# Two-layer gated convolutional sequence network with coefficient-word traces

A Trainium2 kernel in Tile, and a series of changes to it. Each change is traced through the code, then its result is given.

The kernel passes eight units, four per layer, through stages for statistics, normalisation, coefficients, squared features, two depthwise convolutions, skip steps, word traces and gating. `Plan` records every engine call, or each run of calls under `together`, as a group and gives it edges to the earlier groups whose data or PSUM bank it touches. `schedule` then models times, takes ready groups greedily with the tiles of each tag opened in the order of `ORDER`, and `issue` emits the calls sorted by modelled start. Matmuls work mostly on 64-row halves into eight PSUM banks, the scalar and vector engines evacuate these, and `X` stays in SBUF. Tile supplies the semaphores for the order that is emitted.

## The inputs

The reference program's inputs, by name, type and shape:

~~~text
x: float32 [8, 32, 32, 64]
L0_conv_W_curv: float32 [64, 64]
L0_conv_b_curv: float32 [64]
L0_conv_fn_gamma: float32 [64]
L0_conv_fn_beta: float32 [64]
L0_conv_W_det: float32 [64, 64]
L0_conv_b_det: float32 [64]
L0_conv_dw1: float32 [3, 3, 1, 64]
L0_conv_dw2: float32 [3, 3, 1, 64]
L0_conv_bn_gamma: float32 [64]
L0_conv_bn_beta: float32 [64]
L0_conv_W_coeff: float32 [128, 4]
L0_conv_b_coeff: float32 [4]
L0_conv_generators: float32 [4, 64, 64]
L0_conv_W_geo: float32 [384, 64]
L0_conv_b_geo: float32 [64]
L0_conv_W_hol: float32 [3, 64]
L0_conv_b_hol: float32 [64]
L0_conv_W_gate: float32 [64, 64]
L0_conv_b_gate: float32 [64]
L0_conv_layer_scale: float32 [64]
L1_conv_W_curv: float32 [64, 64]
L1_conv_b_curv: float32 [64]
L1_conv_fn_gamma: float32 [64]
L1_conv_fn_beta: float32 [64]
L1_conv_W_det: float32 [64, 64]
L1_conv_b_det: float32 [64]
L1_conv_dw1: float32 [3, 3, 1, 64]
L1_conv_dw2: float32 [3, 3, 1, 64]
L1_conv_bn_gamma: float32 [64]
L1_conv_bn_beta: float32 [64]
L1_conv_W_coeff: float32 [128, 4]
L1_conv_b_coeff: float32 [4]
L1_conv_generators: float32 [4, 64, 64]
L1_conv_W_geo: float32 [384, 64]
L1_conv_b_geo: float32 [64]
L1_conv_W_hol: float32 [3, 64]
L1_conv_b_hol: float32 [64]
L1_conv_W_gate: float32 [64, 64]
L1_conv_b_gate: float32 [64]
L1_conv_layer_scale: float32 [64]
~~~

## The kernel

This version passes the check below. Parts that the changes do not touch are left out, as marked.

~~~python
from contextlib import ExitStack, contextmanager
from itertools import islice
import concourse.bass as bass
import concourse.tile as tile
from concourse import mybir
from concourse._compat import with_exitstack
F32 = mybir.dt.float32
AF = mybir.ActivationFunctionType
ALU = mybir.AluOpType
B, HH, WW, D = 8, 32, 32, 64
S = HH * WW
NB = B // 2
CH = 512
G = 4
SHIFTS = (1, 2, 4)
EPS = 1e-6
P = 128
NW = 341
O1, O2, O3, O4 = 1, 5, 21, 85
VW = NW + 16
MT = ((0, 85), (85, 128), (213, 128))
N_R, N_S, N_F = 85, 149, 213
M_GEO, M_GEOR, M_GN, M_GT, M_END = 6, 12, 15, 19, 23
NRAW = M_END * 64 + 8
B_CURV, B_DET, B_R, B_GATE, B_GEO, B_G, B_END = 0, 1, 2, 5, 6, 10, 14
(V_BCURV, V_GAMMA, V_BETA, V_BDET, V_BR, V_BNG, V_BNB, V_BGEO, V_BHOL, V_BGATE, V_LS, V_WH0) = (
    0, 1, 2, 3, 4, 7, 8, 9, 10, 11, 12, 13)
V_DW1, V_DW2, V_END = 14, 23, 32
C_ID, C_CEN, C_SEL, C_MV, C_MC, C_IDH, C_END = 0, 128, 256, 768, 770, 772, 804
K_MV, K_MC, K_IDH, K_END = 256, 258, 260, 292
SMALL = 8
PAIRS = (3,)
ORDER = """
load:0 words:0 prep:0 stat:0 norm:0 coef:0 geo:0 cv1:0 cv2:0 v0:0 u0:0 u1:0 u2:0 u3:0 tr0:0 v1:0 tr1:0 gram:0 addg:0 fin:0 load:1 stat:1 norm:1 coef:1 geo:1 cv1:1 cv2:1 v0:1 u0:1 u1:1 u2:1 u3:1 tr0:1 v1:1 tr1:1 gram:1 addg:1 fin:1 load:2 stat:2 norm:2 coef:2 geo:2 cv1:2 cv2:2 v0:2 u0:2 u1:2 u2:2 u3:2 tr0:2 v1:2 tr1:2 gram:2 addg:2 fin:2 load:3 stat:3 norm:3 coef:3 geo:3 v0:3 u0:3 u1:3 u2:3 tr0:3 v1:3 tr1:3 gram:3 addg:3 stat:4 norm:4 coef:4 geo:4 cv1:4 cv2:4 u3:3 fin:3 v0:4 u0:4 u1:4 u2:4 u3:4 tr0:4 v1:4 tr1:4 fin:4 stat:5 norm:5 coef:5 geo:5 cv1:5 cv2:5 v0:5 u0:5 u1:5 u2:5 u3:5 tr0:5 v1:5 tr1:5 fin:5 stat:6 norm:6 coef:6 geo:6 cv1:6 cv2:6 v0:6 u0:6 u1:6 u2:6 u3:6 tr0:6 v1:6 tr1:6 fin:6 stat:7 norm:7 coef:7 geo:7 cv1:7 cv2:7 v0:7 u0:7 u1:7 u2:7 u3:7 tr0:7 v1:7 tr1:7 fin:7
"""
class Plan:
    SIGNAL = 0.08
    TABLES = (AF.Tanh, AF.Sqrt)
    class Group:
        pass
    class Engine:
        def __init__(self, plan, name, real):
            self.plan, self.name, self.real = plan, name, real
        def __getattr__(self, op):
            def issue(*args, **kwargs):
                self.plan.add(self.name, op, getattr(self.real, op), args, kwargs)
            return issue
    def __init__(self, tc):
        self.tc = tc
        self.groups = []
        self.open, self.depth = None, 0
        self.access = {}
        self.tags = {}
        self.stage, self.stages = None, {None: []}
    def engine(self, name, real):
        return Plan.Engine(self, name, real)
    def tile(self, pool, shape, tag, name, bufs):
        t = pool.tile(shape, F32, tag=tag, name=name, bufs=bufs)
        self.tags[t.tensor.name] = (tag, bufs)
        return t
    @contextmanager
    def together(self):
        self.depth += 1
        if self.depth == 1:
            self.open = [None]
        yield
        self.depth -= 1
        if self.depth == 0:
            self.open = None
    @staticmethod
    def extent(ap):
# ... lines 72 to 78 left out
        row, col = divmod(ap.offset % dims[0][0], pitch)
        rows = row + 1 + sum(st * (c - 1) // pitch for st, c in dims[1:] if st % pitch == 0)
        span = sum(st * (c - 1) for st, c in dims[1:] if st % pitch)
        if col + span < pitch:
            cols = col + span + 1
        else:
            rows += (col + span) // pitch
            col, cols = 0, pitch
        p = ap.start_partition()
        return ap.tensor.name, p, p + ap.shape[0], row, rows, col, cols, n
    def add(self, engine, op, call, args, kwargs):
        aps = [a for a in list(args) + list(kwargs.values()) if isinstance(a, bass.AP)]
        outs = [args[0]] + [kwargs[k] for k in ("accum_out",) if k in kwargs]
        if self.open is not None and self.open[0] is not None:
            g = self.open[0]
        else:
            g = Plan.Group()
            g.engine, g.calls, g.after, g.order, g.opens, g.users = engine, [], set(), set(), [], []
            g.dma = op == "dma_start"
            g.index = len(self.groups)
            self.groups.append(g)
            self.stages.setdefault(self.stage, []).append(g)
            if self.open is not None:
                self.open[0] = g
        assert g.engine == engine
        g.calls.append((op, call, args, kwargs))
        for a in aps:
            write = any(a is o for o in outs)
            name, *box, _ = self.extent(a)
            seen = self.access.setdefault(name, [])
            if name in self.tags and not seen:
                g.opens.append(name)
            bank = a.space == bass.MemoryType.PSUM
            for i, (h, other, w) in enumerate(seen):
                if h is g:
                    continue
                touch = (write or w) and all(
                    box[d] < other[d + 1] and other[d] < box[d + 1] for d in range(0, 6, 2)
                )
                if touch or (bank and h.engine != engine) or (i == 0 and name in self.tags):
                    (g.order if h.engine == engine and not h.dma and not g.dma else g.after).add(h)
            seen.append((g, box, write))
    def cost(self, g):
        total = transfer = 0.0
        free, begin = {}, -0.03
        for op, _, args, kwargs in g.calls:
            aps = [a for a in list(args) + list(kwargs.values()) if isinstance(a, bass.AP)]
            n = max(self.extent(a)[7] for a in aps)
            if g.dma:
                total += 1.2 if g.engine == "pool" else 0.65
                _, p0, p1, *_, n = self.extent(args[0])
                transfer += (p1 - p0) * n * 4 / (150e3 if "accum_op" in kwargs else 180e3)
            elif g.engine == "pe":
                _, p0, p1, *_, n = self.extent(args[0])
                _, k0, k1, *_ = self.extent(args[1])
                rows = range(k0 // 32, (k1 + 31) // 32) if k1 - k0 <= 64 else range(4)
                cols = range(p0 // 32, (p1 + 31) // 32) if p1 - p0 <= 64 else range(4)
                tiles = [(r, c) for r in rows for c in cols]
                begin = max([begin + 0.055] + [free.get(t, 0.0) for t in tiles])
                k = max(k1 - k0, p1 - p0)
                rate = n / 595 + 0.2 if k <= 32 else n / 620 * (1.12 if k <= 64 or p1 - p0 <= 64 else 1.1) + 0.03
                end = begin + max(rate, 0.12 + (p1 - p0) / 1280)
                free.update((t, end) for t in tiles)
                total = max(total, end)
            elif g.engine == "dve":
                moving = [a for a in aps if self.extent(a)[7] > 1]
                if op == "reciprocal":
                    total += 0.1 + n * 6.5e-3
                elif len(moving) < 3 and all(a.space != bass.MemoryType.PSUM for a in moving):
                    total += 0.14 + n * 0.52e-3
                else:
                    total += 0.14 + n * 1.06e-3
            elif g.engine == "act":
                total += 0.2 + n * 0.833e-3
                g.table = args[2] if op == "activation" and args[2] in self.TABLES else None
            else:
                total += 0.1 + n * (0.5e-3 if op == "memset" else 2.3e-3)
        return total, transfer
    def schedule(self):
        for g in self.groups:
            g.cost, g.transfer = self.cost(g)
            for h in g.after | g.order:
                h.users.append(g)
        sequence = list(self.stages[None])
        left = {stage: iter(groups) for stage, groups in self.stages.items()}
        for word in ORDER.split():
            stage, _, count = word.partition("/")
            sequence += islice(left[stage], int(count) if count else None)
        assert len(sequence) == len(self.groups), "the list leaves something out"
        waiting, free, users, of = {}, {}, {}, {}
        for i, g in enumerate(sequence):
            g.place, g.left = i, len(g.after) + len(g.order)
            for name in g.opens:
                tag, bufs = self.tags[name]
                waiting.setdefault(tag, []).append(name)
                free.setdefault(tag, [0.0] * bufs)
        for name in self.tags:
            users[name] = {id(x[0]) for x in self.access.get(name, ())}
            for i in users[name]:
                of.setdefault(i, []).append(name)
        busy, until = {}, {}
        table = None
        wire = 0.0
        ready = [g for g in self.groups if g.left == 0]
        while ready:
            best = None
            for g in ready:
                t = max([busy.get(g.engine, 0.0)] + [h.end + self.SIGNAL for h in g.after])
                t = max([t] + [h.start if g.engine == "pe" else h.end for h in g.order])
                if best is not None and t > best[0][0]:
                    continue
                need = {}
                for name in g.opens:
                    tag = self.tags[name][0]
                    k = need.get(tag, 0)
                    if waiting[tag][k] != name or k >= len(free[tag]):
                        t = None
                        break
                    t = max(t, free[tag][k])
                    need[tag] = k + 1
                if t is not None and (best is None or (t, g.place) < best[0]):
                    best = ((t, g.place), g)
            assert best is not None, "no buffer comes free"
            (t, _), g = best
            g.start = t
            g.end = t + g.cost
            if g.engine == "act" and not g.dma and g.table not in (None, table):
                table = g.table
                g.end += 1.3
            busy[g.engine] = g.end
            if g.dma:
                wire = max(wire, g.end) + g.transfer
                g.end = wire + 1.9
            elif g.engine == "pe":
                g.end += 0.15
# ... lines 214 to 229 left out
    def issue(self):
        self.schedule()
        for g in sorted(self.groups, key=lambda g: (g.start, g.place)):
            for _, call, args, kwargs in g.calls:
                self.tc.keep_in_program_order(call(*args, **kwargs))
@with_exitstack
def conv_seq_kernel(ctx: ExitStack, tc: tile.TileContext, x, consts, packs, vecs, whols, bcoefs, out):
# ... lines 237 to 242 left out
    keep = ctx.enter_context(tc.tile_pool(name="keep", bufs=1))
    lay = ctx.enter_context(tc.tile_pool(name="lay", bufs=2))
    work = ctx.enter_context(tc.tile_pool(name="work", bufs=2))
    dram = ctx.enter_context(tc.tile_pool(name="dram", bufs=2, space=bass.MemoryType.DRAM))
    ps = ctx.enter_context(tc.tile_pool(name="ps", bufs=8, space=bass.MemoryType.PSUM))
    counter = [0]
    def name(s):
        counter[0] += 1
        return f"{s}_{counter[0]}"
    def bank(s="ps"):
        return plan.tile(ps, [P, CH], "ps", name(s), 8)
    def small(s):
        return plan.tile(work, [P, CH], "small", name(s), SMALL)
    def wide(s):
        return plan.tile(work, [P, G, CH], "wide", name(s), 4)
    cst = keep.tile([P, K_END], F32, tag="cst", name="cst")
    sp.dma_start(cst[:, 0:256], consts[:, 0:256])
    ident = cst[:, C_ID : C_ID + 128]
    eps_t = keep.tile([P, 1], F32, tag="eps", name="eps_t")
    dve.memset(eps_t, EPS)
    mv = keep.tile([P, 2, 2, 32], F32, tag="mv", name="mv")
    dve.memset(mv, 0.0)
    sel = keep.tile([P, 2, 128], F32, tag="sel", name="sel")
    idh = keep.tile([P, 64], F32, tag="idh", name="idh")
# ... lines 267 to 269 left out
    cen = keep.tile([P, 64], F32, tag="cen", name="cen")
# ... lines 271 to 273 left out
    idq = keep.tile([P, 32], F32, tag="idq", name="idq")
# ... lines 275 to 277 left out
    perm = keep.tile([P, 2, 128], F32, tag="perm", name="perm")
# ... lines 279 to 286 left out
    X = keep.tile([P, NB * S], F32, tag="X", name="X")
    XNs = [keep.tile([P, HH + 2, WW + 2], F32, tag=f"XN{i}", name=f"XN{i}") for i in range(3)]
    Y4 = keep.tile([P, 4, 18, WW + 2], F32, tag="Y4", name="Y4")
    pool.memset(Y4, 0.0)
    Y1 = keep.tile([P, HH + 2, WW + 2], F32, tag="Y1", name="Y1")
# ... lines 292 to 296 left out
    def cols(q, c):
        return X[:, q * S + c * CH : q * S + (c + 1) * CH]
    def rows(t, c):
        return t[:, 1 + c * 16 : 17 + c * 16, 1 : WW + 1]
    def img(ap):
        return ap.rearrange("p (r w) -> p r w", w=WW)
    xr = x.rearrange("(h c p n) d -> c p h n d", h=2, c=2 * NB, p=P)
    outr = out.rearrange("(h c p n) d -> c p h (n d)", h=2, c=2 * NB, p=P)
    def load_chunk(q, c):
        xin = plan.tile(work, [P, 4, 2, 64], "small", name("xin"), SMALL)
        for h in range(2):
            (act if h and q == 0 else sp).dma_start(xin[:, :, h, :], xr[2 * q + c, :, h ^ c])
        pt = bank()
        for n in range(4):
            pe.transpose(pt[:, n * 128 : (n + 1) * 128], xin[:, n].rearrange("p h d -> p (h d)"), ident)
        act.copy(cols(q, c).rearrange("p (t n) -> p n t", n=4), pt.rearrange("p (n t) -> p n t", n=4))
    def store_chunk(q, c):
        pt = bank()
        xv = cols(q, c).rearrange("p (t n) -> p n t", n=4)
        for n in range(4):
            pe.transpose(pt[:, n * 128 : (n + 1) * 128], xv[:, n, :], ident)
        yo = plan.tile(work, [P, 2, 256], "small", name("yo"), SMALL)
        act.copy(yo.rearrange("p h (n d) -> p h n d", n=4), pt.rearrange("p (n h d) -> p h n d", n=4, h=2))
        for h in range(2):
            sp.dma_start(outr[2 * q + c][:, h], yo[:, h ^ c])
    class Layer:
        pass
    def letters_of(li):
        L = Layer()
# ... lines 326 to 330 left out
        L.bd = lay.tile([P, B_END, 64], F32, tag="bd", name=f"bd{li}")
# ... lines 332 to 334 left out
        L.gw = lay.tile([P, G, 64], F32, tag="gw", name=f"gw{li}")
        dve.tensor_scalar_mul(L.gw, ga, -0.1)
        return L
    def prepare(L, li):
        side = sp if li else act
        raw, bd, gw = L.raw, L.bd, L.gw
        vec = lay.tile([P, V_END], F32, tag="vec", name=f"vec{li}")
# ... lines 342 to 346 left out
        bco = lay.tile([P, 1], F32, tag="bco", name=f"bco{li}")
# ... lines 348 to 373 left out
        co = lay.tile([P, 2, 2, 32], F32, tag="co", name=f"co{li}")
# ... lines 375 to 381 left out
        br = lay.tile([P, 3], F32, tag="br", name=f"br{li}")
        tt(br, vec[:, V_BR : V_BR + 3], vec[:, V_BDET : V_BDET + 1].to_broadcast([P, 3]), ALU.add)
        dw2 = lay.tile([P, 9], F32, tag="dw2", name=f"dw2_{li}")
        dve.tensor_scalar_mul(dw2, vec[:, V_DW2 : V_DW2 + 9], vec[:, V_BNG : V_BNG + 1])
        dwx = lay.tile([P, 9], F32, tag="dwx", name=f"dwx{li}")
        for i in range(4):
            act.copy(dwx[i * 32 : i * 32 + 32], dw2[(i ^ 1) * 32 : (i ^ 1) * 32 + 32])
        taps = lay.tile([P, 3, 9, 32], F32, tag="taps", name=f"taps{li}")
        for i, w in enumerate((vec[:, V_DW1 : V_DW1 + 9], dw2, dwx)):
            tt(taps[:, i], w.unsqueeze(2).to_broadcast([P, 9, 32]), idq.unsqueeze(1).to_broadcast([P, 9, 32]), ALU.mult)
        lsh = lay.tile([P, 2], F32, tag="lsh", name=f"lsh{li}")
        dve.tensor_scalar_mul(lsh[:, 0:1], vec[:, V_LS : V_LS + 1], 0.5)
        dve.tensor_scalar_mul(lsh[:, 1:2], vec[:, V_BGATE : V_BGATE + 1], 0.5)
        hbc = lay.tile([P, 1], F32, tag="hbc", name=f"hbc{li}")
        tt(hbc, vec[:, V_BHOL : V_BHOL + 1], vec[:, V_BGEO : V_BGEO + 1], ALU.add)
        tt(hbc, hbc, vec[:, V_WH0 : V_WH0 + 1], ALU.add)
        wh2 = lay.tile([P, 3, 2, 64], F32, tag="wh2", name=f"wh2_{li}")
# ... lines 399 to 404 left out
        return L
    def v1(L, i):
        return L.vec[:, i : i + 1]
    def halves(specs):
        with plan.together():
            for h in range(2):
                for o, wt, mov, flip, start, stop in specs:
                    r = slice(h * 64, (h + 1) * 64)
                    t = (h ^ flip) * 64
                    pe.matmul(o[t : t + 64], wt[r], mov[r], start=start, stop=stop)
    def pairs_of_letters(L):
        gw, bd = L.gw, L.bd
        w2 = plan.tile(lay, [P, 16, 64], "w2", name("w2"), 1)
        for a0 in (0, 2):
            p2 = bank()
            for a in (a0, a0 + 1):
                halves([(p2[:, (a - a0) * 256 : (a - a0 + 1) * 256], bd[:, B_G + a], gw.rearrange("p g d -> p (g d)"),
                         0, True, True)])
            dve.tensor_copy(w2[:, a0 * 4 : a0 * 4 + 8, :].rearrange("p w d -> p (w d)"), p2)
        L.w2 = w2
        L.gram = plan.tile(lay, [P, NW + N_S + N_R], "gram", name("gram"), 1)
        L.parts = {}
    def gram(L, quarter):
        gw, bd, w2 = L.gw, L.bd, L.w2
        W = plan.tile(work, [P, 8, NW], "v", name("W"), 2)
        def js(jh):
            j0 = jh * 32 + quarter * 8
            return slice(j0, j0 + 8)
# ... lines 433 to 482 left out
    def add_gram(L, quarter):
        a = 0
        for pq, m, n, f in zip((0, 1, 1), (P, P, N_R), (NW, N_S, N_R), (0, 0, N_S)):
            to, part = L.gram[0:m, a : a + n], L.parts[quarter][pq][0:m, f : f + n]
            a += n
            if quarter == 0:
                dve.tensor_copy(to, part)
            else:
                dve.tensor_add(to, to, part)
    def traces_of_words(L):
        first, rest, short = L.gram[:, 0:NW], L.gram[:, NW : NW + N_S], L.gram[0:N_R, NW + N_S : NW + N_S + N_R]
        T8 = lay.tile([P, 3, NW], F32, tag="T8", name=name("T8"))
        def turn_short(t, q):
            dve.tensor_copy(t[:, 0:1], q[:, 0:1])
            dve.tensor_scalar_mul(t[:, O1:O2], q[:, O1:O2], -1.0)
            dve.tensor_copy(
                t[:, O2:O3].rearrange("p (a b) -> p a b", a=4), q[:, O2:O3].rearrange("p (b a) -> p a b", a=4)
            )
            dve.tensor_scalar_mul(
                t[:, O3:O4].rearrange("p (a b c) -> p a b c", a=4, b=4),
                q[:, O3:O4].rearrange("p (c b a) -> p a b c", a=4, b=4),
                -1.0,
            )
# ... lines 506 to 539 left out
    class Unit:
        R = None
        @property
        def L(self):
            return Ls[self.n // NB]
# ... lines 545 to 570 left out
    def normalise(U):
        L, XN, st = U.L, U.XN, U.st
        dev = small("dev")
        act.activation(dev[:, 0:256], st[:, 0:256], AF.Sqrt, bias=eps_t)
        rden = plan.tile(work, [P, 128], "rden", name("rden"), 1)
        dve.scalar_tensor_tensor(rden, dev[:, 128:256], 1.0, dev[:, 0:128], ALU.add, ALU.mult)
        dve.reciprocal(rden, rden)
        pr = [bank() for i in range(4)]
        with plan.together():
            for c in range(2):
                for i in range(4):
                    r = slice(32 * i, 32 * i + 32)
                    pe.matmul(pr[i][:, c * 128 : (c + 1) * 128], sel[r, c], rden[r], start=True, stop=True)
        for i in range(4):
            xn = XN[:, 1 : HH + 1].rearrange("p (c i r) w -> p i c r w", c=2, i=4)[:, i, :, :, 1 : WW + 1]
            dve.tensor_mul(xn, xn, pr[i][:, 0:256].rearrange("p (c r w) -> p c r w", c=2, w=WW))
        for c in range(2):
            xn = rows(XN, c)
            act.activation(xn, xn, AF.Identity, bias=v1(L, V_BETA), scale=v1(L, V_GAMMA))
    def coefficients(U, c, f):
        cb = plan.tile(work, [P, G, CH], "cb", name("cb"), 4)
        for h in range(2):
            sp.dma_start(cb[h * 64 : (h + 1) * 64], U.cd[h ^ f, :, c * CH : (c + 1) * CH].partition_broadcast(64))
        return cb
    def coefficients_of(U):
        L, q, XN = U.L, U.q, U.XN
        xn = [rows(XN, c) for c in range(2)]
        pd = [bank(), bank()]
        halves([(pd[c], L.bd[:, B_DET], xn[c], c, True, True) for c in range(2)])
        det, sq = [], []
        for c in range(2):
            det.append(small("det"))
            act.activation(det[c], pd[c], AF.Identity, bias=v1(L, V_BDET))
            sq.append(wide("sq"))
            act.activation(sq[c][:, 3], pd[c], AF.Square, bias=v1(L, V_BDET))
        p8 = bank()
        with plan.together():
            for j, rows8 in enumerate((det, U.cv)):
                for i in range(4):
# ... lines 610 to 612 left out
                    )
        c8 = small("c8")
        act.activation(c8[:, 0:256], p8[:, 0:256], AF.Tanh, bias=L.bco)
        cd = plan.tile(dram, [2, G, S + 8], "cd", name("cd"), 4)
        cf = cd.rearrange("h g s -> (h g) s")
        for i in range(4):
            sp.dma_start(cf[:, i * 256 : (i + 1) * 256], c8[32 * i : 32 * i + 8, 0:256])
        sp.dma_start(cf[:, S : S + 8], c8[0:8, 0:8])
        ct = plan.tile(work, [P, 8, 11], "ct", name("ct"), 1)
        sp.dma_start(ct, bass.AP(tensor=cf.tensor, offset=cf.offset, ap=[[8, P], [S + 8, 8], [1, 11]]))
        U.cd = cd
        U.cb = [coefficients(U, 0, 0), coefficients(U, 1, 0)]
        cd8 = plan.tile(work, [P, 11, 8], "cj", name("cj"), 2)
        act.copy(cd8, ct.rearrange("p c j -> p j c"))
        ct = cd8
        u1 = plan.tile(work, [P, 10, 8], "u1", name("u1"), 2)
        dve.tensor_add(u1, ct[:, 0:10], ct[:, 1:11])
        U.ct, U.u1 = ct, u1
        U.sq = sq
    def features(U):
        L, XN, sq = U.L, U.XN, U.sq
        xn = [rows(XN, c) for c in range(2)]
        for i in range(3):
            pr = [bank(), bank()]
            halves([(pr[c], L.bd[:, B_R + i], xn[c], c, True, True) for c in range(2)])
            for c in range(2):
                act.activation(sq[c][:, i], pr[c], AF.Square, bias=L.br[:, i : i + 1])
        pg = [bank(), bank()]
        for i in range(4):
            halves([(pg[c], L.bd[:, B_GEO + i], sq[c][:, i], c, i == 0, i == 3) for c in range(2)])
        U.geo = []
        for c in range(2):
            geo = plan.tile(work, [P, CH], "GEO", name("GEO"), 4)
            act.copy(geo, pg[c])
            U.geo.append(geo)
    def tap(t, i):
        return t[:, i // 3 : i // 3 + HH, i % 3 : i % 3 + WW]
    def inner(t):
        return t[:, 1 : HH + 1, 1 : WW + 1]
    TURN = (0, 2, 1, 3)
    def convolve_on_vector(U):
        act.mul(inner(Y1), tap(U.XN, 0), v1(U.L, V_DW1))
        for i in range(1, 9):
            dve.scalar_tensor_tensor(inner(Y1), tap(U.XN, i), v1(U.L, V_DW1 + i), inner(Y1), ALU.mult, ALU.add)
    def convolve_again_on_vector(U):
        xn = inner(U.XN)
        act.activation(xn, xn, AF.Identity, bias=v1(U.L, V_BNB), scale=-1.0)
        for i in range(9):
            dve.scalar_tensor_tensor(xn, tap(Y1, i), U.L.dw2[:, i : i + 1], xn, ALU.mult, ALU.add)
    def shifted(i, k):
        return 16 * k + i // 3, 16 * k + i // 3 + 16, i % 3, i % 3 + WW
    def convolve_once(U):
        if U.n in PAIRS:
            return
        if U.n - 1 not in PAIRS:
            convolve_on_vector(U)
            return
        pair = (units[U.n - 1], U)
        py = [bank("py") for k in range(4)]
        for part in range(3):
            with plan.together():
                for i in range(3 * part, 3 * part + 3):
                    for r in range(4):
                        p = slice(32 * r, 32 * r + 32)
                        for k in range(4):
                            o = (r + TURN[k]) % 4 * 32
                            y0, y1, x0, x1 = shifted(i, k % 2)
                            V = pair[k // 2]
                            pe.matmul(
                                py[k][o : o + 32], V.L.taps[p, 0, i], V.XN[p, y0:y1, x0:x1],
                                start=(i == 0), stop=(i == 8),
                            )
        for k in range(4):
            act.copy(Y4[:, k, 1:17, 1 : WW + 1], img(py[k]))
            row, of = (17, slice(0, WW)) if k % 2 == 0 else (0, slice(CH - WW, CH))
            for h in range(2):
                act.copy(Y4[h * 64 : (h + 1) * 64, k, row, 1 : WW + 1], py[k ^ 1][(1 - h) * 64 : (2 - h) * 64, of])
    def convolve_again(U):
        if U.n in PAIRS:
            return
        if U.n - 1 not in PAIRS:
            convolve_again_on_vector(U)
            return
        pair = (units[U.n - 1], U)
        py = [bank("py") for k in range(4)]
        for part in range(3):
            with plan.together():
                for i in range(3 * part, 3 * part + 3):
                    for r in range(4):
# ... lines 702 to 709 left out
        for k in range(4):
            V = pair[k // 2]
            xn = rows(V.XN, k % 2)
            dve.scalar_tensor_tensor(xn, img(py[k]), v1(V.L, V_BNB), xn, ALU.add, ALU.subtract)
    def exchanged(src, s):
        t = small(s)
        d = t if len(src.shape) == 2 else img(t)
        for h in range(2):
            act.copy(d[h * 64 : (h + 1) * 64], src[(1 - h) * 64 : (2 - h) * 64])
        return t
    def spread(cb, xk):
        u = wide("u")
        if len(xk.shape) == 2:
            dve.tensor_mul(u, cb, xk.unsqueeze(1).to_broadcast([P, G, CH]))
        else:
            dve.tensor_mul(
                u.rearrange("p g (r w) -> p g r w", w=WW),
                cb.rearrange("p g (r w) -> p g r w", w=WW),
                xk.unsqueeze(1).to_broadcast([P, G, CH // WW, WW]),
            )
        return u
    def apply(L, us, more=()):
        pa = [bank(), bank()]
        with plan.together():
            for g in range(G):
                halves([(pa[c], L.bd[:, B_G + g], us[c][:, g], c, g == 0, g == G - 1 and not more) for c in range(2)])
            for i, pair in enumerate(more):
                halves([(pa[c], idh, pair[c], c, False, i == len(more) - 1) for c in range(2)])
        return pa
    def word_coefficients(U, b):
        ct, u1 = U.ct, U.u1
        bs = slice(4 * b, 4 * b + 4)
        tt = dve.tensor_tensor
        u2 = plan.tile(work, [P, 10, 4, 4], "u2", name("u2"), 2)
        tt(
            u2,
            ct[:, 0:10, bs].unsqueeze(3).to_broadcast([P, 10, 4, 4]),
            ct[:, 1:11, bs].unsqueeze(2).to_broadcast([P, 10, 4, 4]),
            ALU.mult,
        )
        u2f = u2.rearrange("p j a b -> p j (a b)")
        v = plan.tile(work, [P, 8, NW], "v", name("v"), 2)
        pool.memset(v[:, 0:8, 0:1], 1.0)
        a1, b1 = u1[:, 0:8, bs], u1[:, 2:10, bs]
        a2, b2 = u2f[:, 0:8], u2f[:, 2:10]
        tt(v[:, 0:8, O1:O2], a1, b1, ALU.add)
        t2 = small("t2v")[:, 0:128].rearrange("p (j a b) -> p j a b", j=8, a=4)
        tt(
            t2,
# ... lines 759 to 771 left out
        )
        t3 = small("t3v")
        tt(
            t3.rearrange("p (j a b) -> p j a b", j=8, b=4),
# ... lines 776 to 786 left out
        pv = plan.tile(work, [P, 4, VW], "pv", name("pv"), 2)
# ... lines 788 to 792 left out
    def correlate(U, v, pv, mi):
        m0, mn = MT[mi]
        n = VW if mi == 0 else NW
        pc = bank("pc")
        with plan.together():
          for j in range(4):
            pe.matmul(pc[0:mn, 0:n], v[:, 4 + j, m0 : m0 + mn], pv[:, j, 0:n], start=(j == 0), stop=(j == 3))
        return pc
    def contract(U, b, mi, pc):
        mn = MT[mi][1]
        if U.R is None:
            U.R = plan.tile(work, [P, 3, 2, 2], "R", name("R"), 2)
            U.R2 = plan.tile(work, [1, 2], "R2", name("R2"), 2)
# ... lines 806 to 817 left out
    def hol_bias(U):
        L, R, R2 = U.L, U.R, U.R2
        dve.tensor_add(R[:, 1], R[:, 1], R[:, 2])
        dve.tensor_add(R[0:N_R, 1], R[0:N_R, 1], R[0:N_R, 0])
        dve.tensor_add(R[0:1, 1, 1], R[0:1, 1, 1], R[0:1, 0, 0])
        ph = bank()
        o = ph[:, 0:2]
        with plan.together():
            pe.matmul(o, L.wh[:, 2], R[:, 1, 0], start=True, stop=False)
            pe.matmul(o, L.wh[:, 1], R[:, 1, 1], start=False, stop=False)
            pe.matmul(o, L.wh[0:1, 0], R2[0:1], start=False, stop=True)
        hb = plan.tile(work, [P, 2], "hb", name("hb"), 2)
        act.activation(hb[0:64], ph[0:64, 0:2], AF.Identity, bias=L.hbc[0:64])
        for i in range(2):
            act.activation(hb[64:128, i : i + 1], ph[64:128, 1 - i : 2 - i], AF.Identity, bias=L.hbc[64:128])
        return hb
    def start_skip(U):
        U.pa = apply(U.L, [spread(U.cb[c], U.xs[c]) for c in range(2)])
    def second_skip(U):
        turned = plan.tile(work, [P, G, CH], "cb", name("cb"), 4)
        for h in range(2):
            act.copy(turned[h * 64 : (h + 1) * 64], U.cb[1][(1 - h) * 64 : (2 - h) * 64])
        cbs = [U.cb[0], turned]
        us = []
        for c in range(2):
            us.append(spread(cbs[c], U.pa[c]))
            y1 = small("y1")
            act.mul(y1, U.pa[c], -0.3)
            pool.dma_start(cols(U.q, c), y1, accum_op=ALU.add)
        U.pa = apply(U.L, us)
    def third_skip(U):
        us = []
        for c in range(2):
            u = wide("u")
            dve.scalar_tensor_tensor(
                u, U.pa[c].unsqueeze(1).to_broadcast([P, G, CH]), -0.001, U.cb[c], ALU.mult, ALU.mult
            )
            us.append(u)
            y2 = small("y2")
            act.mul(y2, U.pa[c], 0.03)
            x = cols(U.q, c)
            if c == 0:
                pool.dma_start(x, y2, accum_op=ALU.add)
            else:
                for h in range(2):
                    pool.dma_start(x[h * 64 : (h + 1) * 64], y2[(1 - h) * 64 : (2 - h) * 64], accum_op=ALU.add)
        pa = apply(U.L, us)
        for c in range(2):
            x = cols(U.q, c)
            dve.tensor_add(x, x, pa[c])
    def traces(U, b, vp):
        pcs = [correlate(U, *vp, mi) for mi in range(3)]
        for mi in range(3):
            contract(U, b, mi, pcs[mi])
    def stream(U):
        cx = [rows(U.XN, c) for c in range(2)]
        us = [spread(U.cb[c], cx[c]) for c in range(2)]
        for c in range(2):
            dve.tensor_add(img(U.geo[c]), img(U.geo[c]), cx[c])
        pa = apply(U.L, us, more=(U.geo,))
        U.stream = [small("stream"), small("stream")]
        for c in range(2):
            act.copy(U.stream[c], pa[c])
    def finish(U):
        L = U.L
        hb = hol_bias(U)
        for c in range(2):
            act.activation(U.stream[c], U.stream[c], AF.Identity, bias=hb[:, c : c + 1])
        pg = [bank(), bank()]
        end = U.n == 2 * NB - 1
        halves([(pg[c], L.bd[:, B_GATE], U.stream[c], 0 if end else c, True, True) for c in range(2)])
        for c in range(2):
            gate = small("gate")
            act.activation(gate, pg[c], AF.Tanh, bias=L.lsh[:, 1:2], scale=0.5)
            if c and not end:
                gate = exchanged(gate, "gx")
            dve.scalar_tensor_tensor(gate, gate, 1.0, U.stream[c], ALU.add, ALU.mult)
            x = cols(U.q, c)
            dve.scalar_tensor_tensor(x, gate, L.lsh[:, 0:1], x, ALU.mult, ALU.add)
        if U.last:
            for c in range(2):
                store_chunk(U.q, c)
    units = []
    for n in range(2 * NB):
        U = Unit()
        U.n, U.q, U.last, U.XN = n, n % NB, n >= NB, XNs[n % 3]
        units.append(U)
    Ls = [None, None]
    def load(U):
        if not U.last:
            if U.n == 0:
                Ls[0] = letters_of(0)
# ... lines 910 to 918 left out
    def prepare_next(U):
        if U.n == 0:
            Ls[1] = letters_of(1)
            prepare(Ls[1], 1)
    def gram_of_next(U):
        if U.n < 4:
            if U.n == 0:
                pairs_of_letters(Ls[1])
            gram(Ls[1], U.n)
    def add_gram_of_next(U):
        if U.n < 4:
            add_gram(Ls[1], U.n)
        if U.n == 3:
            traces_of_words(Ls[1])
    def first_words(U):
        if U.n == 0:
            pairs_of_letters(Ls[0])
            for quarter in range(4):
                gram(Ls[0], quarter)
                add_gram(Ls[0], quarter)
            traces_of_words(Ls[0])
    def first_v(U):
        U.v0 = word_coefficients(U, 0)
    def second_v(U):
        U.v1 = word_coefficients(U, 1)
    def first_traces(U):
        traces(U, 0, U.v0)
    def second_traces(U):
        traces(U, 1, U.v1)
    stages = dict(
        load=load,
        words=first_words,
        prep=prepare_next,
        stat=statistics,
        norm=normalise,
        coef=coefficients_of,
        geo=features,
        cv1=convolve_once,
        cv2=convolve_again,
        v0=first_v,
        u0=start_skip,
        u1=second_skip,
        u2=third_skip,
        u3=stream,
        tr0=first_traces,
        v1=second_v,
        tr1=second_traces,
        gram=gram_of_next,
        addg=add_gram_of_next,
        fin=finish,
    )
    late = ("u3", "fin")
    def record(U, names):
        for stage in names:
            plan.stage = f"{stage}:{U.n}"
            stages[stage](U)
    for U in units:
        for stage in stages:
            if U.n not in PAIRS or stage not in late:
                record(U, [stage])
            if stage == "cv2" and U.n - 1 in PAIRS:
                record(units[U.n - 1], late)
    plan.issue()
# ... lines 982 to 996 left out
def _layer(np, inputs, li):
    w = {k[len(f"L{li}_conv_") :]: np.asarray(v) for k, v in inputs.items() if k.startswith(f"L{li}_conv_")}
    geo = w["W_geo"].reshape(6, 64, 64)
    mats = [w["W_curv"], w["W_det"]] + [np.roll(w["W_det"], s, axis=1) for s in SHIFTS] + [w["W_gate"]]
    mats += list(geo) + [np.roll(geo[2 * i + 1], s, axis=0) for i, s in enumerate(SHIFTS)]
    mats += list(w["generators"]) + [g.T for g in w["generators"]]
    mats += [w["W_coeff"][:64], w["W_coeff"][64:]]
# ... lines 1004 to 1014 left out
def kernel(**inputs):
# ... lines 1016 to 1022 left out
    def given(name, a):
        a = _np.ascontiguousarray(a)
        arrays[name] = a
        return nc.dram_tensor(name, a.shape, _mybir.dt.from_np(a.dtype), kind="ExternalInput").ap()
# ... lines 1027 to 1030 left out
    out = nc.dram_tensor("out_0", (B * S, D), _mybir.dt.float32, kind="ExternalOutput").ap()
# ... lines 1032 to 1036 left out
~~~

## The check

Each version is built for the chip and then run in the instruction-level simulator with its race detector on. The run must end, and the outputs must be finite and agree with the reference within bounds. A version can fail by a data race (a PSUM bank conflict among them), a semaphore race, a deadlock, NaN or inf, wrong values, a read of memory that it has not written, or a refusal by the build. The simulator fills memory that was never written with NaN and refuses most reads of bytes that still belong to an earlier tile. Tile gives a tile its slot at its first write; tiles of one tag take their slots in the order in which the code first writes them, while other ready work may be reordered; a deadlock over slots is found when the kernel is built.

## Change 1, to the kernel above

~~~diff
--- before.py
+++ after.py
@@ -134,10 +134,10 @@
                 rows = range(k0 // 32, (k1 + 31) // 32) if k1 - k0 <= 64 else range(4)
                 cols = range(p0 // 32, (p1 + 31) // 32) if p1 - p0 <= 64 else range(4)
                 tiles = [(r, c) for r in rows for c in cols]
-                begin = max([begin + 0.055] + [free.get(t, 0.0) for t in tiles])
+                begin = max([begin + (0.055 if k1 - k0 <= 32 else 0.03)] + [free.get(t, 0.0) for t in tiles])
                 k = max(k1 - k0, p1 - p0)
-                rate = n / 595 + 0.2 if k <= 32 else n / 620 * (1.12 if k <= 64 or p1 - p0 <= 64 else 1.1) + 0.03
-                end = begin + max(rate, 0.12 + (p1 - p0) / 1280)
+                rate = n / 595 + 0.2 if k <= 32 else n / 620 * 1.08
+                end = begin + max(rate, 0.1 + (p1 - p0) / 1280)
                 free.update((t, end) for t in tiles)
                 total = max(total, end)
             elif g.engine == "dve":
~~~

The change lowers the durations that `Plan.cost` assigns to tensor-engine matmuls of more than 32 rows, from which `schedule` derives the issue order. Two things are to be checked: whether `schedule` still finds a free slot for every tile in `waiting` under the new timings, and whether the `after` and `order` edges alone keep every read behind its write in whatever order `issue` emits.

`schedule` fills `waiting` from `sequence`, which comes from `ORDER` before any time is known. A group may be taken when its `left` is 0, its tile is the name at `waiting[tag][k]`, and `k` is below `len(free[tag])`. Costs enter only as times, through `busy`, `h.end` and `max(t, free[tag][k])`. Taking one ready group never disables another, because a slot of a tag can go only to the next name in that tag's list. Durations therefore decide when a group is taken and not whether. Lists and slot counts are those of the kernel above, so "no buffer comes free" cannot arise.

`add` makes an edge for each overlap that involves a write, for each use of a PSUM bank by another engine, and from a tile's first writer to every later user. A group starts at `h.end + self.SIGNAL` or later for `after`, and behind `h` through `busy` for `order`. The new costs stay positive: `begin` starts at -0.03 + 0.03 = 0 and `end` lies at least 0.1 beyond. The sort in `issue` thus emits every writer before its reader, and Tile waits accordingly.

Verdict: it passes the check.

Result: the version passed the check.

## Change 2, on top of change 1

~~~diff
--- before.py
+++ after.py
@@ -29,9 +29,10 @@
 C_ID, C_CEN, C_SEL, C_MV, C_MC, C_IDH, C_END = 0, 128, 256, 768, 770, 772, 804
 K_MV, K_MC, K_IDH, K_END = 256, 258, 260, 292
 SMALL = 8
+COPIED = (3,)
 PAIRS = (3,)
 ORDER = """
-load:0 words:0 prep:0 stat:0 norm:0 coef:0 geo:0 cv1:0 cv2:0 v0:0 u0:0 u1:0 u2:0 u3:0 tr0:0 v1:0 tr1:0 gram:0 addg:0 fin:0 load:1 stat:1 norm:1 coef:1 geo:1 cv1:1 cv2:1 v0:1 u0:1 u1:1 u2:1 u3:1 tr0:1 v1:1 tr1:1 gram:1 addg:1 fin:1 load:2 stat:2 norm:2 coef:2 geo:2 cv1:2 cv2:2 v0:2 u0:2 u1:2 u2:2 u3:2 tr0:2 v1:2 tr1:2 gram:2 addg:2 fin:2 load:3 stat:3 norm:3 coef:3 geo:3 v0:3 u0:3 u1:3 u2:3 tr0:3 v1:3 tr1:3 gram:3 addg:3 stat:4 norm:4 coef:4 geo:4 cv1:4 cv2:4 u3:3 fin:3 v0:4 u0:4 u1:4 u2:4 u3:4 tr0:4 v1:4 tr1:4 fin:4 stat:5 norm:5 coef:5 geo:5 cv1:5 cv2:5 v0:5 u0:5 u1:5 u2:5 u3:5 tr0:5 v1:5 tr1:5 fin:5 stat:6 norm:6 coef:6 geo:6 cv1:6 cv2:6 v0:6 u0:6 u1:6 u2:6 u3:6 tr0:6 v1:6 tr1:6 fin:6 stat:7 norm:7 coef:7 geo:7 cv1:7 cv2:7 v0:7 u0:7 u1:7 u2:7 u3:7 tr0:7 v1:7 tr1:7 fin:7
+load:0 words:0 prep:0 stat:0 norm:0 coef:0 geo:0 cv1:0 cv2:0 v0:0 u0:0 u1:0 u2:0 gp:0 u3:0 tr0:0 v1:0 tr1:0 gram:0 addg:0 fin:0 load:1 stat:1 norm:1 coef:1 geo:1 cv1:1 cv2:1 v0:1 u0:1 u1:1 u2:1 gp:1 u3:1 tr0:1 v1:1 tr1:1 gram:1 addg:1 fin:1 load:2 stat:2 norm:2 coef:2 geo:2 cv1:2 cv2:2 v0:2 u0:2 u1:2 u2:2 gp:2 u3:2 tr0:2 v1:2 tr1:2 gram:2 addg:2 fin:2 load:3 stat:3 norm:3 coef:3 geo:3 v0:3 u0:3 u1:3 u2:3 tr0:3 v1:3 tr1:3 gram:3 addg:3 stat:4 norm:4 coef:4 geo:4 cv1:4 cv2:4 u3:3 fin:3 v0:4 u0:4 u1:4 u2:4 gp:4 u3:4 tr0:4 v1:4 tr1:4 fin:4 stat:5 norm:5 coef:5 geo:5 cv1:5 cv2:5 v0:5 u0:5 u1:5 u2:5 gp:5 u3:5 tr0:5 v1:5 tr1:5 fin:5 stat:6 norm:6 coef:6 geo:6 cv1:6 cv2:6 v0:6 u0:6 u1:6 u2:6 gp:6 u3:6 tr0:6 v1:6 tr1:6 fin:6 stat:7 norm:7 coef:7 geo:7 cv1:7 cv2:7 v0:7 u0:7 u1:7 u2:7 gp:7 u3:7 tr0:7 v1:7 tr1:7 fin:7
 """
 class Plan:
     SIGNAL = 0.08
@@ -147,7 +148,7 @@
                 elif len(moving) < 3 and all(a.space != bass.MemoryType.PSUM for a in moving):
                     total += 0.14 + n * 0.52e-3
                 else:
-                    total += 0.14 + n * 1.06e-3
+                    total += 0.1 + n * 1.055e-3
             elif g.engine == "act":
                 total += 0.2 + n * 0.833e-3
                 g.table = args[2] if op == "activation" and args[2] in self.TABLES else None
@@ -632,19 +633,46 @@
     def features(U):
         L, XN, sq = U.L, U.XN, U.sq
         xn = [rows(XN, c) for c in range(2)]
-        for i in range(3):
+        if U.n in COPIED:
+            for i in range(3):
+                pr = [bank(), bank()]
+                halves([(pr[c], L.bd[:, B_R + i], xn[c], c, True, True) for c in range(2)])
+                for c in range(2):
+                    act.activation(sq[c][:, i], pr[c], AF.Square, bias=L.br[:, i : i + 1])
+            pg = [bank(), bank()]
+            for i in range(4):
+                halves([(pg[c], L.bd[:, B_GEO + i], sq[c][:, i], c, i == 0, i == 3) for c in range(2)])
+            U.geo = []
+            for c in range(2):
+                geo = plan.tile(work, [P, CH], "GEO", name("GEO"), 2)
+                act.copy(geo, pg[c])
+                U.geo.append(geo)
+            return
+        for i in (0, 2):
             pr = [bank(), bank()]
-            halves([(pr[c], L.bd[:, B_R + i], xn[c], c, True, True) for c in range(2)])
+            halves([(pr[c], L.bd[:, B_R + i], xn[c], c ^ (i == 0), True, True) for c in range(2)])
             for c in range(2):
                 act.activation(sq[c][:, i], pr[c], AF.Square, bias=L.br[:, i : i + 1])
-        pg = [bank(), bank()]
-        for i in range(4):
-            halves([(pg[c], L.bd[:, B_GEO + i], sq[c][:, i], c, i == 0, i == 3) for c in range(2)])
-        U.geo = []
-        for c in range(2):
-            geo = plan.tile(work, [P, CH], "GEO", name("GEO"), 4)
-            act.copy(geo, pg[c])
-            U.geo.append(geo)
+    def feature_sums(U):
+        if U.n in COPIED:
+            return
+        L, sq = U.L, U.sq
+        xn = [rows(U.XN, c) for c in range(2)]
+        U.sums = sums = [bank(), bank()]
+        pr = [bank(), bank()]
+        def feature(c):
+            return pr[c], L.bd[:, B_R + 1], xn[c], 1 - c, True, True
+        def term(c, i, start=False, stop=False):
+            return sums[c], L.bd[:, B_GEO + i], sq[c][:, i], int(i < 2), start, stop
+        halves([feature(0), term(1, 3, start=True)])
+        act.activation(sq[0][:, 1], pr[0], AF.Square, bias=L.br[:, 1:2])
+        with plan.together():
+            halves([term(0, 0, start=True), term(1, 2)])
+            halves([term(0, 1), feature(1)])
+        act.activation(sq[1][:, 1], pr[1], AF.Square, bias=L.br[:, 1:2])
+        with plan.together():
+            halves([term(1, 1), term(0, 2)])
+            halves([term(1, 0), term(0, 3)])
     def tap(t, i):
         return t[:, i // 3 : i // 3 + HH, i % 3 : i % 3 + WW]
     def inner(t):
@@ -728,11 +756,12 @@
                 xk.unsqueeze(1).to_broadcast([P, G, CH // WW, WW]),
             )
         return u
-    def apply(L, us, more=()):
-        pa = [bank(), bank()]
+    def apply(L, us, more=(), pa=None):
+        first = pa is None
+        pa = pa or [bank(), bank()]
         with plan.together():
             for g in range(G):
-                halves([(pa[c], L.bd[:, B_G + g], us[c][:, g], c, g == 0, g == G - 1 and not more) for c in range(2)])
+                halves([(pa[c], L.bd[:, B_G + g], us[c][:, g], c, first and g == 0, g == G - 1 and not more) for c in range(2)])
             for i, pair in enumerate(more):
                 halves([(pa[c], idh, pair[c], c, False, i == len(more) - 1) for c in range(2)])
         return pa
@@ -872,12 +901,19 @@
     def stream(U):
         cx = [rows(U.XN, c) for c in range(2)]
         us = [spread(U.cb[c], cx[c]) for c in range(2)]
-        for c in range(2):
-            dve.tensor_add(img(U.geo[c]), img(U.geo[c]), cx[c])
-        pa = apply(U.L, us, more=(U.geo,))
+        if U.n in COPIED:
+            for c in range(2):
+                dve.tensor_add(img(U.geo[c]), img(U.geo[c]), cx[c])
+            pa = apply(U.L, us, more=(U.geo,))
+            U.stream = [small("stream"), small("stream")]
+            for c in range(2):
+                act.copy(U.stream[c], pa[c])
+            return
+        turned = exchanged(cx[1], "cx")
+        apply(U.L, us, pa=U.sums)
         U.stream = [small("stream"), small("stream")]
-        for c in range(2):
-            act.copy(U.stream[c], pa[c])
+        dve.tensor_add(img(U.stream[0]), img(U.sums[0]), cx[0])
+        dve.tensor_add(U.stream[1], U.sums[1], turned)
     def finish(U):
         L = U.L
         hb = hol_bias(U)
@@ -953,6 +989,7 @@
         norm=normalise,
         coef=coefficients_of,
         geo=features,
+        gp=feature_sums,
         cv1=convolve_once,
         cv2=convolve_again,
         v0=first_v,
~~~

Except for `COPIED` units, the change moves the geometric sums into a new stage `gp`, leaves them in the PSUM banks `U.sums`, and lets `apply` accumulate onto them, besides retuning the vector cost. Two things are to be checked: whether the flips and start flags give each half of `U.sums` every term once, and whether the `ps` and `wide` slots held until `gp` and `stream` permit every later first write.

`halves` sends row half `h` to output half `h ^ flip`. `sq[c][:, 0]` and `sq[c][:, 1]` are made with flip `1 - c`, `sq[c][:, 2]` and `sq[c][:, 3]` with flip `c`. `term` flips once more for `i < 2`, so each term reaches `sums[c]` with flip `c`, as `apply` does. Bank 0 takes terms 0 (start), 1, 2, 3, bank 1 takes 3 (start), 2, 1, 0, and `first` is false in `apply`.

The source row half of a bank half changes once, at the last group. Its first matmul, `term(1, 1)`, waits for the activation of `sq[1][:, 1]`, which waits for `feature(1)`, the last matmul of the group before. By the Trainium skill's TensorE page matmuls complete in program order, so all earlier writes have landed.

`sq` holds two of four `wide` slots until `gp`, and `u0`, `u1`, `u2` each open two that their `apply` finishes with. `gp` opens four of eight banks and `u3` none. Unit 4 also holds `py[2]` and `py[3]` until `gp` has read `XN`, which makes six; the stages listed between `cv2:4` and `gp:4` need nothing from `gp` and can use the other six banks.

Verdict: it passes the check.

Result: the version passed the check.

## Change 3, on top of change 2

~~~diff
--- before.py
+++ after.py
@@ -135,10 +135,10 @@
                 rows = range(k0 // 32, (k1 + 31) // 32) if k1 - k0 <= 64 else range(4)
                 cols = range(p0 // 32, (p1 + 31) // 32) if p1 - p0 <= 64 else range(4)
                 tiles = [(r, c) for r in rows for c in cols]
-                begin = max([begin + (0.055 if k1 - k0 <= 32 else 0.03)] + [free.get(t, 0.0) for t in tiles])
+                begin = max([begin + 0.055] + [free.get(t, 0.0) for t in tiles])
                 k = max(k1 - k0, p1 - p0)
-                rate = n / 595 + 0.2 if k <= 32 else n / 620 * 1.08
-                end = begin + max(rate, 0.1 + (p1 - p0) / 1280)
+                rate = n / 595 + 0.2 if k <= 32 else n / 620 * (1.12 if k <= 64 or p1 - p0 <= 64 else 1.1) + 0.03
+                end = begin + max(rate, 0.12 + (p1 - p0) / 1280)
                 free.update((t, end) for t in tiles)
                 total = max(total, end)
             elif g.engine == "dve":
~~~

The change puts the earlier, larger tensor-engine matmul cost formula back into `Plan.cost`, leaving the `gp` stage and the vector cost as they are. Two things are to be checked: whether the order computed from these costs still frees a `ps` bank for every tile while `U.sums` stays open, and whether `cv2` cannot overwrite `XN` before `feature_sums` has read it.

`gp` opens two banks for `sums` and two for `pr`. The `pr` banks end with their two squares. `sums` lasts until the two `dve.tensor_add` calls of `stream`, and `gp` stands directly before `u3` in `ORDER`, where `apply` gets `pa=U.sums` and opens nothing. Four of eight banks are used, or six in unit 4, whose `py[2]` and `py[3]` wait for `gp`. Costs enter `schedule` only as times: the name at the head of `waiting` and the length of `free` decide whether a group can go, and no other group can claim the head's slot. Larger matmul costs delay a bank but cannot deny it.

`ORDER` lists `cv2` before `gp`, but `stages` records `gp` first. When the write of `XN` in `cv2` is added, the access list already holds the reads of `feature(0)` and `feature(1)`, so `touch` puts the groups that read its rows into `after`. `left` stays above 0 until these are taken, and the start is at least `h.end + self.SIGNAL`; `place` only breaks ties. `XN` is read unconvolved under any costs.

Verdict: it passes the check.

Result: the version passed the check.

## Change 4, on top of change 2

~~~diff
--- before.py
+++ after.py
@@ -633,12 +633,12 @@
     def features(U):
         L, XN, sq = U.L, U.XN, U.sq
         xn = [rows(XN, c) for c in range(2)]
+        for i in range(3):
+            pr = [bank(), bank()]
+            halves([(pr[c], L.bd[:, B_R + i], xn[c], c ^ (i < 2 and U.n not in COPIED), True, True) for c in range(2)])
+            for c in range(2):
+                act.activation(sq[c][:, i], pr[c], AF.Square, bias=L.br[:, i : i + 1])
         if U.n in COPIED:
-            for i in range(3):
-                pr = [bank(), bank()]
-                halves([(pr[c], L.bd[:, B_R + i], xn[c], c, True, True) for c in range(2)])
-                for c in range(2):
-                    act.activation(sq[c][:, i], pr[c], AF.Square, bias=L.br[:, i : i + 1])
             pg = [bank(), bank()]
             for i in range(4):
                 halves([(pg[c], L.bd[:, B_GEO + i], sq[c][:, i], c, i == 0, i == 3) for c in range(2)])
@@ -656,23 +656,14 @@
     def feature_sums(U):
         if U.n in COPIED:
             return
-        L, sq = U.L, U.sq
-        xn = [rows(U.XN, c) for c in range(2)]
-        U.sums = sums = [bank(), bank()]
-        pr = [bank(), bank()]
-        def feature(c):
-            return pr[c], L.bd[:, B_R + 1], xn[c], 1 - c, True, True
-        def term(c, i, start=False, stop=False):
-            return sums[c], L.bd[:, B_GEO + i], sq[c][:, i], int(i < 2), start, stop
-        halves([feature(0), term(1, 3, start=True)])
-        act.activation(sq[0][:, 1], pr[0], AF.Square, bias=L.br[:, 1:2])
+        U.sums = [bank(), bank()]
+        w = U.L.bd[:, B_GEO : B_GEO + 4]
         with plan.together():
-            halves([term(0, 0, start=True), term(1, 2)])
-            halves([term(0, 1), feature(1)])
-        act.activation(sq[1][:, 1], pr[1], AF.Square, bias=L.br[:, 1:2])
-        with plan.together():
-            halves([term(1, 1), term(0, 2)])
-            halves([term(1, 0), term(0, 3)])
+            for i in range(2):
+                for k in (i, i + 2):
+                    j = 2 * i + 2 - k
+                    halves([(U.sums[0], w[:, k], U.sq[0][:, k], int(k < 2), i == 0 and k == i, False),
+                            (U.sums[1], w[:, j], U.sq[1][:, j], int(j < 2), i == 0 and k == i, False)])
     def tap(t, i):
         return t[:, i // 3 : i // 3 + HH, i % 3 : i % 3 + WW]
     def inner(t):
~~~

The change computes all three squared features in a loop at the head of `features`, keeping the later loop over 0 and 2, and reduces `feature_sums` to accumulation matmuls. Two things are to be checked: whether the remaining loop rewrites `sq` with the same values and flips, and whether the `k` and `j` indices give each bank of `U.sums` all four terms with one start per half.

For a unit outside `COPIED` the new loop makes `sq[c][:, 0]` with flip `c ^ 1` and `sq[c][:, 2]` with flip `c`. The kept loop uses `c ^ (i == 0)`, which gives the same two flips, with the same weights and `L.br` columns. Unit 3 returns before it. The rewrite repeats equal values.

In `feature_sums` `k` runs 0, 2, 1, 3 and `j` runs 2, 0, 3, 1, so each bank receives all four terms once, and only the first `halves` call starts. The flips of bank 0, however, are 1, 0, 1, 0. With `k` = 0, row half 1 writes `U.sums[0][0:64]`. With `k` = 2, row half 0 writes the same 64 partitions, and only one matmul, into `U.sums[1]`, lies between.

Nothing waits there: the inputs are squares whose activations never depended on the first write. The Trainium skill's PSUM page says that matmuls from different row tiles into one bank and quadrant collide and that software must order them. The two 512-column writes race on `U.sums[0]`.

Verdict: it fails with a data race.

Result: the version failed with a data race.

~~~text
PsumBankConflict: PSUM bank conflict (core 0): PE WRITE(ps_116_222) and the earlier PE WRITE(ps_116_222) both use PSUM bank 3, partitions 0-31, and nothing orders them: the earlier instruction is PE instruction #437 and engine PE is only synchronized with PE instructions through #418. PSUM collision: two Tensor Engine matmuls from different row tiles (stationary operands at SBUF partitions 64 and 0, tiling mode 64x64) write the same PSUM bank quadrant (partitions 0-63 and 0-63) without ordering. The PE array runs different row tiles of one tiling mode concurrently; on trn2 this is NRT error 1004 (PSUM_COLLISION) at 4 or more fp32 columns per matmul and silently wrong sums at 1-2 columns. Order the two with a semaphore wait, or put them on different banks. (neuron-cc's scheduler fences such pairs, in a pass concourse does not run; Tile serializes the accesses to each PSUM bank.)
[cut]
~~~

## Change 5, on top of change 2

~~~diff
--- before.py
+++ after.py
@@ -633,12 +633,12 @@
     def features(U):
         L, XN, sq = U.L, U.XN, U.sq
         xn = [rows(XN, c) for c in range(2)]
+        for i in range(3):
+            pr = [bank(), bank()]
+            halves([(pr[c], L.bd[:, B_R + i], xn[c], c ^ (i < 2 and U.n not in COPIED), True, True) for c in range(2)])
+            for c in range(2):
+                act.activation(sq[c][:, i], pr[c], AF.Square, bias=L.br[:, i : i + 1])
         if U.n in COPIED:
-            for i in range(3):
-                pr = [bank(), bank()]
-                halves([(pr[c], L.bd[:, B_R + i], xn[c], c, True, True) for c in range(2)])
-                for c in range(2):
-                    act.activation(sq[c][:, i], pr[c], AF.Square, bias=L.br[:, i : i + 1])
             pg = [bank(), bank()]
             for i in range(4):
                 halves([(pg[c], L.bd[:, B_GEO + i], sq[c][:, i], c, i == 0, i == 3) for c in range(2)])
@@ -647,12 +647,6 @@
                 geo = plan.tile(work, [P, CH], "GEO", name("GEO"), 2)
                 act.copy(geo, pg[c])
                 U.geo.append(geo)
-            return
-        for i in (0, 2):
-            pr = [bank(), bank()]
-            halves([(pr[c], L.bd[:, B_R + i], xn[c], c ^ (i == 0), True, True) for c in range(2)])
-            for c in range(2):
-                act.activation(sq[c][:, i], pr[c], AF.Square, bias=L.br[:, i : i + 1])
     def feature_sums(U):
         if U.n in COPIED:
             return
~~~

The change computes all three squared features in one loop in `features`, drops the early return and the loop over 0 and 2, and leaves `feature_sums` as it was. Two things are to be checked: whether the second write of `sq[c][:, 1]` in `feature_sums` agrees with the first in value and flip, and whether `XN` is still unconvolved when `feature(c)` reads it.

The new loop makes `sq[c][:, 1]` with flip `c ^ True`, weight `B_R + 1` and bias `L.br[:, 1:2]`. `feature(c)` uses flip `1 - c`, the same number, with the same weight, bias and `xn[c]`. The second square therefore stores equal values over the first. For unit 3 the condition `U.n not in COPIED` is false, so all flips are `c`, and nothing follows its `GEO` copies that the dropped `return` had guarded.

`stages` lists `geo` and `gp` before `cv1` and `cv2`, so the reads of `XN` by `feature(0)` and `feature(1)` are recorded before `cv2` writes it. Each such write gets the groups that read its rows in `after`, and `XN` is still unconvolved when they read.

The last group of `feature_sums` changes the row half that feeds each half of `sums`. Its first matmul, `term(1, 1)`, reads the second write of `sq[1][:, 1]`. That activation reads `pr[1]`, completed by the final matmul of the preceding group, so the tensor engine waits there until the earlier writes to both banks are done.

Verdict: it passes the check.

Result: the version passed the check.

## Change 6, on top of change 2

~~~diff
--- before.py
+++ after.py
@@ -633,12 +633,12 @@
     def features(U):
         L, XN, sq = U.L, U.XN, U.sq
         xn = [rows(XN, c) for c in range(2)]
+        for i in range(3):
+            pr = [bank(), bank()]
+            halves([(pr[c], L.bd[:, B_R + i], xn[c], c ^ (i < 2 and U.n not in COPIED), True, True) for c in range(2)])
+            for c in range(2):
+                act.activation(sq[c][:, i], pr[c], AF.Square, bias=L.br[:, i : i + 1])
         if U.n in COPIED:
-            for i in range(3):
-                pr = [bank(), bank()]
-                halves([(pr[c], L.bd[:, B_R + i], xn[c], c, True, True) for c in range(2)])
-                for c in range(2):
-                    act.activation(sq[c][:, i], pr[c], AF.Square, bias=L.br[:, i : i + 1])
             pg = [bank(), bank()]
             for i in range(4):
                 halves([(pg[c], L.bd[:, B_GEO + i], sq[c][:, i], c, i == 0, i == 3) for c in range(2)])
@@ -647,32 +647,17 @@
                 geo = plan.tile(work, [P, CH], "GEO", name("GEO"), 2)
                 act.copy(geo, pg[c])
                 U.geo.append(geo)
-            return
-        for i in (0, 2):
-            pr = [bank(), bank()]
-            halves([(pr[c], L.bd[:, B_R + i], xn[c], c ^ (i == 0), True, True) for c in range(2)])
-            for c in range(2):
-                act.activation(sq[c][:, i], pr[c], AF.Square, bias=L.br[:, i : i + 1])
     def feature_sums(U):
         if U.n in COPIED:
             return
-        L, sq = U.L, U.sq
-        xn = [rows(U.XN, c) for c in range(2)]
-        U.sums = sums = [bank(), bank()]
-        pr = [bank(), bank()]
-        def feature(c):
-            return pr[c], L.bd[:, B_R + 1], xn[c], 1 - c, True, True
-        def term(c, i, start=False, stop=False):
-            return sums[c], L.bd[:, B_GEO + i], sq[c][:, i], int(i < 2), start, stop
-        halves([feature(0), term(1, 3, start=True)])
-        act.activation(sq[0][:, 1], pr[0], AF.Square, bias=L.br[:, 1:2])
+        U.sums = [bank(), bank()]
+        w = U.L.bd[:, B_GEO : B_GEO + 4]
         with plan.together():
-            halves([term(0, 0, start=True), term(1, 2)])
-            halves([term(0, 1), feature(1)])
-        act.activation(sq[1][:, 1], pr[1], AF.Square, bias=L.br[:, 1:2])
-        with plan.together():
-            halves([term(1, 1), term(0, 2)])
-            halves([term(1, 0), term(0, 3)])
+            for i in range(2):
+                for k in (i, i + 2):
+                    j = 2 * i + 2 - k
+                    halves([(U.sums[0], w[:, k], U.sq[0][:, k], int(k < 2), i == 0 and k == i, False),
+                            (U.sums[1], w[:, j], U.sq[1][:, j], int(j < 2), i == 0 and k == i, False)])
     def tap(t, i):
         return t[:, i // 3 : i // 3 + HH, i % 3 : i % 3 + WW]
     def inner(t):
~~~

The change computes all three squared features in one loop in `features` and reduces `feature_sums` to accumulation matmuls from `U.sq` into `U.sums`. Two things are to be checked: whether the `k` and `j` pairing gives each bank of `U.sums` every term with matching flip and one start per half, and whether the `ps` and `wide` slots suffice in the order that `schedule` now finds.

`k` takes 0, 2, 1, 3 and `j = 2 * i + 2 - k` takes 2, 0, 3, 1. Each bank gets every term once, and `i == 0 and k == i` is true only in the first `halves` call, which covers both halves. The squares carry flip `1 - c` for indices 0 and 1 and `c` for 2 and 3, so each sum ends with flip `c`. In slots, each `pr` pair of `features` ends with its two squares, `gp` opens only two banks, and `sq` keeps two of four `wide` slots while the skip stages use two. That is enough.

The order of the terms decides. The first call sends `sq[0][:, 0]` with flip 1, so row half 1 writes `U.sums[0][0:64]`. The second call opens with `sq[0][:, 2]` and flip 0, so row half 0 writes that same bank half, with one matmul between. No wait lies between, because every operand was finished by activations independent of the first write. The Trainium skill's TensorE page has such row tiles running concurrently, a few nanoseconds apart. The two writes race in `U.sums[0]`, on a chip as well.

Verdict: it fails with a data race.

Result: the version failed with a data race.

~~~text
PsumBankConflict: PSUM bank conflict (core 0): PE WRITE(ps_112_218) and the earlier PE WRITE(ps_112_218) both use PSUM bank 7, partitions 0-31, and nothing orders them: the earlier instruction is PE instruction #429 and engine PE is only synchronized with PE instructions through #410. PSUM collision: two Tensor Engine matmuls from different row tiles (stationary operands at SBUF partitions 64 and 0, tiling mode 64x64) write the same PSUM bank quadrant (partitions 0-63 and 0-63) without ordering. The PE array runs different row tiles of one tiling mode concurrently; on trn2 this is NRT error 1004 (PSUM_COLLISION) at 4 or more fp32 columns per matmul and silently wrong sums at 1-2 columns. Order the two with a semaphore wait, or put them on different banks. (neuron-cc's scheduler fences such pairs, in a pass concourse does not run; Tile serializes the accesses to each PSUM bank.)
[cut]
~~~
